# Reordering of the attention pipeline's output stage and of its ending for the last two images

A Trainium2 kernel in raw Bass, reviewed for correctness before it was run.

## The reference

~~~python
import numpy as np
import jax
import jax.numpy as jnp
def _softmax(x, axis=-1):
    return jax.nn.softmax(x, axis=axis)
def _gelu(x):
    return jax.nn.gelu(x, approximate=True)
def _silu(x):
    return jax.nn.silu(x)
def _sigmoid(x):
    return jax.nn.sigmoid(x)
def _layernorm(x, axis=-1, eps=1e-05):
    m = jnp.mean(x, axis=axis, keepdims=True)
    v = jnp.var(x, axis=axis, keepdims=True)
    return (x - m) / jnp.sqrt(v + eps)
def _scatter_add(tgt, idx, src, axis=0):
    return tgt.at[idx].add(src)
def _segment_sum(src, seg, n):
    return jax.ops.segment_sum(src, seg, n)
kernel_name = 'mk_conv_preact_d2_conv_nhwc256_r2_291665'
def setup_inputs(seed: int=0):
    np.random.seed(seed)
    _w = jnp.asarray
    def _rec_inputs():
        import jax
        import jax.numpy as jnp
        _gk = jax.random.key(seed)
        x = 7.22e-05 + 1 * jax.random.normal(jax.random.fold_in(_gk, 1), (32, 32, 32, 128), jnp.float32)
        return x
    x = _rec_inputs()
    def _L0_conv_setup():
        import jax, jax.numpy as jnp
        import numpy as np
        B, V, H, CIN, S = (32, 32, 32, 128, 128)
        key = jax.random.key(seed)
        k1, k2 = jax.random.split(key)
        x = jax.random.normal(k1, (B, V, H, CIN), dtype=jnp.float32)
        accumulators = jax.random.uniform(k2, (V, H, CIN, S), dtype=jnp.float32, minval=0.1, maxval=1.1)
        return {'x': x, 'accumulators': accumulators}
    _L0_conv_all = _L0_conv_setup()
    _L0_conv_in = {k: v for k, v in _L0_conv_all.items() if k in ('accumulators',)}
    del _L0_conv_all
    def _L1_conv_setup():
        import jax, jax.numpy as jnp
        import numpy as np
        NEG_SLOPE = 0.01
        LN_EPS = 1e-05
        L2_EPS = 1e-12
        key = jax.random.key(seed)
        ks = jax.random.split(key, 8)
        B, T, N, C = (16, 32, 32, 128)
        local_feat = jax.random.normal(ks[0], (B, T, N, C), dtype=jnp.float32)
        global_feat = jax.random.normal(ks[1], (B, C), dtype=jnp.float32)
        pos = jax.random.normal(ks[2], (B, T * N, 3), dtype=jnp.float32)
        adj_w = jax.random.normal(ks[3], (C, C), dtype=jnp.float32) * (1.0 / np.sqrt(C))
        affine_w = jax.random.normal(ks[4], (C, C), dtype=jnp.float32) * np.sqrt(2.0 / C)
        affine_b = jnp.zeros((C,), dtype=jnp.float32)
        ln_g = jnp.ones((C,), dtype=jnp.float32)
        ln_b = jnp.zeros((C,), dtype=jnp.float32)
        return {'local_feat': local_feat, 'global_feat': global_feat, 'pos': pos, 'adj_w': adj_w, 'affine_w': affine_w, 'affine_b': affine_b, 'ln_g': ln_g, 'ln_b': ln_b}
    _L1_conv_all = _L1_conv_setup()
    _L1_conv_in = {k: v for k, v in _L1_conv_all.items() if k in ('global_feat', 'pos', 'adj_w', 'affine_w', 'affine_b', 'ln_g', 'ln_b')}
    del _L1_conv_all
    return {'x': x, 'L0_conv_accumulators': _L0_conv_in['accumulators'], 'L1_conv_global_feat': _L1_conv_in['global_feat'], 'L1_conv_pos': _L1_conv_in['pos'], 'L1_conv_adj_w': _L1_conv_in['adj_w'], 'L1_conv_affine_w': _L1_conv_in['affine_w'], 'L1_conv_affine_b': _L1_conv_in['affine_b'], 'L1_conv_ln_g': _L1_conv_in['ln_g'], 'L1_conv_ln_b': _L1_conv_in['ln_b']}
def reference(x, L0_conv_accumulators, L1_conv_global_feat, L1_conv_pos, L1_conv_adj_w, L1_conv_affine_w, L1_conv_affine_b, L1_conv_ln_g, L1_conv_ln_b):
    import jax
    import jax.numpy as jnp
    def _L0_conv_ref(x, accumulators):
        import jax, jax.numpy as jnp
        import numpy as np
        B, V, H, CIN, S = (32, 32, 32, 128, 128)
        log_w = jax.nn.log_softmax(jnp.log(accumulators), axis=2)
        xs = jnp.transpose(x, (1, 2, 0, 3))
        x_max = jnp.max(xs, axis=-1, keepdims=True)
        w_max = jnp.max(log_w, axis=2, keepdims=True)
        prod = jnp.einsum('vhbk,vhks->vhbs', jnp.exp(xs - x_max), jnp.exp(log_w - w_max))
        out_scopes_first = jnp.log(prod) + x_max + w_max
        return jnp.transpose(out_scopes_first, (2, 0, 1, 3))
    def _L1_conv_ref(local_feat, global_feat, pos, adj_w, affine_w, affine_b, ln_g, ln_b):
        import jax, jax.numpy as jnp
        import numpy as np
        NEG_SLOPE = 0.01
        LN_EPS = 1e-05
        L2_EPS = 1e-12
        B, T, N, C = local_feat.shape
        x = local_feat.reshape(B, T * N, C)
        nrm = jnp.sqrt(jnp.sum(x * x, axis=-1, keepdims=True))
        nf = x / jnp.maximum(nrm, L2_EPS)
        A = jnp.einsum('bnc,cd,bmd->bnm', nf, adj_w, nf)
        A = 5.0 * (A - jnp.max(A, axis=-1, keepdims=True))
        A = jax.nn.softmax(A, axis=-1)
        h = jnp.einsum('bmc,dc->bmd', x, affine_w) + affine_b
        h = jnp.einsum('bnm,bmc->bnc', A, h)
        mu = jnp.mean(h, axis=-1, keepdims=True)
        var = jnp.mean(jnp.square(h - mu), axis=-1, keepdims=True)
        h = (h - mu) / jnp.sqrt(var + LN_EPS) * ln_g + ln_b
        h = jnp.where(h >= 0, h, NEG_SLOPE * h)
        return h.reshape(B, T, N, C)
    def _gn(v, G=32, eps=1e-05):
        B_, H_, W_, C_ = v.shape
        g = v.reshape(B_, H_, W_, G, C_ // G)
        m = jnp.mean(g, axis=(1, 2, 4), keepdims=True)
        s = jnp.var(g, axis=(1, 2, 4), keepdims=True)
        return ((g - m) / jnp.sqrt(s + eps)).reshape(v.shape)
    def _ln_c(v, eps=1e-06):
        m = jnp.mean(v, axis=-1, keepdims=True)
        s = jnp.var(v, axis=-1, keepdims=True)
        return (v - m) / jnp.sqrt(s + eps)
    def _ln_t(v, eps=1e-05):
        m = jnp.mean(v, axis=-1, keepdims=True)
        s = jnp.var(v, axis=-1, keepdims=True)
        return (v - m) / jnp.sqrt(s + eps)
    def _to_tokens(v):
        B_, H_, W_, C_ = v.shape
        return v.reshape(B_, H_ * W_, C_)
    def _from_tokens(t, like):
        return t.reshape(like.shape)
    x = x + _L0_conv_ref(_gn(x), L0_conv_accumulators)
    x = x + _L1_conv_ref(_gn(x), L1_conv_global_feat, L1_conv_pos, L1_conv_adj_w, L1_conv_affine_w, L1_conv_affine_b, L1_conv_ln_g, L1_conv_ln_b)
    return x
_drawn_inputs = setup_inputs
def setup_inputs(seed=0):
    import zlib
    import numpy as np
    out = dict(_drawn_inputs(seed))
    spreads = {'L1_conv_affine_b': (0.0, 0.1), 'L1_conv_ln_g': (1.0, 0.2), 'L1_conv_ln_b': (0.0, 0.1)}
    factors = {}
    for name, (base, spread) in spreads.items():
        noise = np.random.default_rng([zlib.crc32(name.encode()), seed]).standard_normal(out[name].shape)
        drawn = base * np.exp(spread * noise) if base else spread * noise
        out[name] = jnp.asarray(drawn.astype(out[name].dtype))
    for name, factor in factors.items():
        out[name] = (out[name] * factor).astype(out[name].dtype)
    return out
~~~

## The kernel before

This version passed the check below.

Parts that the change does not touch are left out, as marked.

~~~python
from contextlib import ExitStack
import concourse.bass as bass
import numpy as np
from concourse import mybir
F32 = mybir.dt.float32
F32R = mybir.dt.float32r
I32 = mybir.dt.int32
ALU = mybir.AluOpType
ACT = mybir.ActivationFunctionType
AX = mybir.AxisListType
P = 128
B = 32
NPOS = 1024
C = 128
G = 32
GC = C // G
GN_EPS, LN_EPS, NORM_MIN, SLOPE, SHARP = 1e-5, 1e-5, 1e-12, 0.01, 5.0
LIMIT = 24.0
KAPPA = LN_EPS**0.5
Q = 4
CJ = 4
CP = Q * CJ
NCH = NPOS // CP
GP = 128
GCH = GP // CP
NGR = NPOS // GP
WS = 4
LOADS = 16
IPL = B // LOADS
PIECES = (2, 4)
NS = 12
BATCHES = ((0, 0, 16), (0, 16, 26), (0, 26, 32), (1, 0, 4), (1, 4, 32))
TT = NPOS // P
HW = NPOS // 2
HT = TT // 2
UN = 2 * TT
RING = 4
LAG = 4
PAIR_ROOM = (1, 5)
AWAY = 7
BACK = 10
CAST = (3, 7, 11, 14)
QR = NPOS // Q
QH = HW // Q
def casts_before(g):
    return (g // UN) * len(CAST) + sum(k < g % UN for k in CAST)
def build(nc, x, acc, adj_w, aff_w, aff_b, ln_g, ln_b, out, norm_rows, factor_rows):
    ctx = ExitStack()
    with ctx:
        def sem(name):
            return ctx.enter_context(nc.semaphore(name))
        def sb(name, shape, dt=F32, c=ctx):
            return c.enter_context(nc.sbuf_tensor(name, shape, dt))
        X = sb("X", [P, B, NPOS])
# ... lines 55 to 64 left out
        RS = sb("RS", [P, B])
        NB = sb("NB", [P, B])
# ... lines 67 to 75 left out
        LL = sb("LL", [P, 2, 2, CJ * C], c=l0)
        tmp = ExitStack()
        H = sb("H", [P, P], c=tmp)
# ... lines 79 to 86 left out
        ET = sb("ET", [P, 2, B, GP], c=l0)
# ... lines 88 to 92 left out
        NU = sb("NU", [P, NPOS], c=l1)
        ZB = sb("ZB", [P, NPOS], c=l1)
        SQ = sb("SQ", [P, NPOS], c=l1)
# ... lines 96 to 110 left out
        ZT = [ZB[:, :], room[0]]
# ... lines 112 to 118 left out
        GT = OpF[:, :, :].rearrange("p t c -> p (t c)")
        hh_tiles, hl_tiles = [t[:, :, :, :].rearrange("p s t c -> p (s t) c") for t in (hh, hl)]
        PS = ctx.enter_context(nc.psum_tensor("PS", [P, 8, 512], F32))
        TR = [PS[:, i, :] for i in (4, 5)]
        SETUP = PS[:, 7, :]
        SL = [PS[:, i, :] for i in range(RING)]
        OO = [PS[:, i, :] for i in (4, 5)]
# ... lines 126 to 164 left out
        uTl_ready = sem("uTl_ready")
        values_made = sem("values_made")
        hf_ready = sem("hf_ready")
        hh_ready = sem("hh_ready")
        hl_ready = sem("hl_ready")
        logits_ready = sem("logits_ready")
        weights_ready = sem("weights_ready")
        weights_cast = sem("weights_cast")
        weights_split = sem("weights_split")
        attended = sem("attended")
        output_taken = sem("output_taken")
        q_made = sem("q_made")
        q_roots = sem("q_roots")
        q_steps = sem("q_steps")
        rq_loaded = sem("rq_loaded")
        output_weighted = sem("output_weighted")
        output_centred = sem("output_centred")
        affine_done = sem("affine_done")
        leaky_done = sem("leaky_done")
        residual_added = sem("residual_added")
        last_steps = sem("last_steps")
        last_spread = sem("last_spread")
        last_centred = sem("last_centred")
        stored = sem("stored")
        g_pe = sem("g_pe")
        g_act = sem("g_act")
        g_dve = sem("g_dve")
        g_dma = sem("g_dma")
        NCONST = 9
        block = ctx.enter_context(nc.Block())
        def sums_of(i):
            return W1 if i == 4 else W0
        def norms_of(b):
            return OO[0] if b == 1 else W0
        LAST = 7
        last_out, last_sq = [pairs[(B - 1) % 2][:, t, HW:2 * HW] for t in (0, 1)]
        last_y = SQ[:, HW:2 * HW]
        def half(e):
            return slice(e * HW, (e + 1) * HW)
        def uslot(b, e):
            return e * (1 + b % 2)
        def hslot(b, e):
            return 2 * (b % 2) + e
        def place(b):
            return b if b < B - AWAY else b - (B - AWAY)
        def width(b):
            return NPOS if b < B - 1 else HW
        def out_of(b):
            return pairs[b % 2][:, 0, 0:width(b)]
        def fac_of(b):
            return pairs[b % 2][:, 1, 0:width(b)]
        def means_of(b):
            return NU[:, :] if b < B - 1 else SQ[:, 0:HW]
        def rows_of(b):
            return qms if b < B - 1 else last_qms
        def moments_of(b):
            return W1 if b < B - 1 else W0
        def broadcast(row):
            return row.unsqueeze(1).broadcast_to([1, P, row.shape[-1]])
        GD_TILE, GA_TILE, GP_TILE = 3, 1, 3
        GD_PREP, GA_PREP, GP_PREP = 18, 3, 5
        GD_FIN, GA_FIN, GP_FIN = 10, 2, 2
        GD = GD_PREP + TT * GD_TILE + 2 * GD_FIN
        GA = GA_PREP + TT * GA_TILE + 2 * GA_FIN
        GPE = GP_PREP + TT * GP_TILE + 2 * GP_FIN
        GM = 16 * (Q + 2)
        @block.sync
        def _(sp):
# ... lines 233 to 245 left out
                sp.dma_start(out[B - AWAY + i, :, :], room[i]).then_inc(spilled[i], 16)
            def put_rn(b):
                sp.wait_ge(n2_steps, 3 * (b + 1))
                sp.dma_start(norm_rows[b, :].rearrange("(q n) -> q n", q=Q), n2y[0:P:32, :]).then_inc(n2_kept, 16)
            def load_rn(b):
                sp.wait_ge(n2_kept, 16 * b)
                sp.wait_ge(nTl_ready, b)
                sp.dma_start(SQ[:, :], norm_rows[b:b + 1, :].broadcast_to([P, NPOS])).then_inc(rn_loaded, 16)
            def put_rq(b):
                sp.wait_ge(q_steps, 4 * (b + 1))
                sp.dma_start(factor_rows[b, :, 0:width(b)].rearrange("t (q n) -> q t n", q=Q), rows_of(b)[0:P:32, :, :])\
                    .then_inc(q_kept, 16)
            def load_rq(b):
                sp.wait_ge(q_kept, 16 * (b + 1))
                if b == B - 1:
                    sp.wait_ge(nTl_ready, B)
                elif b:
                    sp.wait_ge(output_centred, b)
                else:
                    sp.wait_ge(stat_steps, 5 * NS)
                sp.dma_start(fac_of(b), factor_rows[b, 1:2, 0:width(b)].broadcast_to([P, width(b)])).then_inc(rq_loaded, 16)
                sp.dma_start(means_of(b), factor_rows[b, 0:1, 0:width(b)].broadcast_to([P, width(b)])).then_inc(rq_loaded, 16)
            def store(b):
                sp.wait_ge(residual_added, b + 1)
                sp.dma_start(out[b, :, 0:width(b)], X[:, place(b), 0:width(b)]).then_inc(stored, 16)
            def bring_back(i):
                sp.dma_start(X[:, i, :], out[B - AWAY + i, :, :]).then_inc(returned, 16)
            def attention():
                sp.wait_ge(x_added, NCH)
                for i in range(AWAY):
                    spill(i)
                for b in range(-2, B + 2):
                    if b >= 2:
                        store(b - 2)
                    if 1 <= b < B:
                        put_rq(b - 1)
                    if 1 <= b + 2 < B:
                        put_rn(b + 2)
                    if 1 <= b < B:
                        load_rq(b - 1)
                    if 1 <= b + 2 < B:
                        load_rn(b + 2)
                    if BACK <= b < BACK + AWAY:
                        sp.wait_ge(stored, 16 * (BACK - 1))
                        sp.wait_ge(spilled[b - BACK], 16)
                        bring_back(b - BACK)
                    if b == B - 1:
# ... lines 293 to 315 left out
        def _(pool):
# ... lines 317 to 345 left out
                                   ALU.subtract).then_inc(nTl_ready, 1)
            def lower(hl_, hf_, hh_):
                return pool.tensor_tensor(hl_.rearrange("p t c -> p (t c)"), hf_,
                                          hh_.rearrange("p t c -> p (t c)").bitcast(F32), ALU.subtract)
            def values_lower(b):
                pool.wait_ge(hh_ready, 2 * (b + 1))
                s = HT * hslot(b, 0)
                lower(hl_tiles[:, s:s + TT, :], room[3], hh_tiles[:, s:s + TT, :]).then_inc(hl_ready, 2)
            def first_values_lower(e):
                pool.wait_ge(hh_ready, e + 1)
                lower(hl[:, e, :, :], hf[:, e, :], hh[:, e, :, :]).then_inc(hl_ready, 1)
            def scale_output(b):
                pool.wait_ge(rq_loaded, 32 * (b + 1))
                pool.tensor_tensor(fac_of(b), out_of(b), fac_of(b), ALU.mult).then_inc(output_weighted, 1)
                pool.wait_ge(output_weighted, b + 1)
                pool.tensor_tensor(fac_of(b), fac_of(b), means_of(b), ALU.subtract).then_inc(output_centred, 1)
            def add_residual(b):
                pool.wait_ge(leaky_done, b + 1)
                xv = X[:, place(b), :]
                pool.tensor_tensor(xv, xv, out_of(b), ALU.add).then_inc(residual_added, 1)
            def attention():
                for e in (0, 1):
                    first_values_lower(e)
                for b in range(B + 1):
                    if b + 1 < B:
                        unit_tokens(b + 1)
                        tokens_lower(b + 1)
                    if b >= 2:
                        add_residual(b - 2)
                    if b + 1 < B:
                        values_lower(b + 1)
                    if b:
                        scale_output(b - 1)
            pool.wait_ge(flag_ready, 1)
            bounded = pool.value_load(flag[0:1, 0:1], min_val=0, max_val=1)
            with pool.If(bounded == 1):
                attention()
            with pool.Else():
                pool.wait_ge(stat_steps, 5 * NS)
        @block.scalar
        def _(act):
            act.preload_act_table_set("natural_log_exp_and_others")
            act.wait_ge(setup_products, 3)
            act.activation(squares[:, :], SETUP[:, 2 * C:3 * C], ACT.Square, accum_out=col[:, :]).then_inc(gram_squared, 1)
            def roots(i):
                _, lo, hi = BATCHES[i]
                act.wait_ge(stat_steps, NS * i + 8)
                act.activation(yr[:, lo:hi], vv[:, lo:hi], ACT.Ln).then_inc(stat_roots, 1)
                act.wait_ge(stat_roots, 2 * i + 1)
                act.activation(yr[:, lo:hi], yr[:, lo:hi], ACT.Exp, scale=-0.5).then_inc(stat_roots, 1)
            def exps(g, images):
                for b in images:
                    act.activation(ET[:, g % 2, b, :], X[:, b, g * GP:(g + 1) * GP], ACT.Exp,
                                   bias=NB[:, b:b + 1], scale=RS[:, b:b + 1]).then_inc(exps_ready, 1)
            def logs(c):
                act.wait_ge(products_ready, c + 1)
                if c >= 2:
# ... lines 403 to 411 left out
            for c in range(NCH):
                g, i = divmod(c, GCH)
                if g + 1 < NGR:
                    if i == 0 and g:
                        act.wait_ge(products_ready, GCH * g)
                    exps(g + 1, range(i * per, (i + 1) * per))
                logs(c)
            def token_squares(b):
                if b == 0:
                    act.wait_ge(stat_steps, 4 * NS)
                elif b == 1:
                    act.wait_ge(spilled[0], 16)
                    act.wait_ge(away_read, 1)
                else:
                    if b == BATCHES[3][2]:
                        act.wait_ge(stat_steps, 5 * NS)
# ... lines 428 to 445 left out
            def queries_upper(b, e):
                act.wait_ge(queries_made, 2 * b + e + 1)
                if b and e == 0:
                    act.wait_ge(logits_ready, UN * (b - 1) + TT)
                act.activation(uTh[:, uslot(b, e), :], W0, ACT.Copy).then_inc(uTh_ready, 1)
# ... lines 451 to 470 left out
            def take_output(b, e):
                act.wait_ge(attended, UN * b + (e + 1) * TT)
                if b >= 2:
                    act.wait_ge(residual_added, b - 1)
                elif e == 0:
                    for i in (0, 1):
# ... lines 477 to 479 left out
            def deviation_roots(b):
                w = width(b) // Q
                act.wait_ge(q_made, b + 1)
                if b:
                    act.wait_ge(q_steps, 4 * b)
                else:
                    act.wait_ge(spilled[4], 16)
                act.activation(qa[:, 0:w], moments_of(b)[:, w:2 * w], ACT.Ln).then_inc(q_roots, 1)
# ... lines 488 to 491 left out
                    act.wait_ge(q_kept, 16 * b)
                act.activation(rows_of(b)[:, 1, :], qa[:, 0:w], ACT.Exp, scale=-0.5).then_inc(q_roots, 1)
            def affine(b):
                act.wait_ge(output_centred, b + 1)
                act.activation(out_of(b), fac_of(b), ACT.Identity, bias=lbc[:, :], scale=gcol[:, :]).then_inc(affine_done, 1)
            def first_upper():
                act.wait_ge(first_half[0], 1)
                act.activation(nTh[:, 0, half(0)], SQ[:, half(0)], ACT.Copy).then_inc(first_half[1], 1)
                act.wait_ge(nT_ready, 1)
                act.activation(nTh[:, 0, half(1)], SQ[:, half(1)], ACT.Copy).then_inc(nTh_ready, 1)
            def opening():
                roots(3)
                token_squares(0)
                token_squares(1)
                norm_roots(0)
                first_upper()
                norm_roots(1)
                queries_upper(0, 0)
                first_values_upper(0)
            def closing():
                act.wait_ge(attended, UN * B)
                act.activation(last_sq, OO[1], ACT.Square).then_inc(output_taken, 1)
                act.activation(last_out, OO[1], ACT.Copy).then_inc(output_taken, 1)
                act.wait_ge(last_spread, 1)
                act.wait_ge(nTl_ready, B)
                act.activation(last_y, SL[0], ACT.Ln).then_inc(last_steps, 1)
                act.wait_ge(last_steps, 1)
                act.activation(last_y, last_y, ACT.Exp, scale=-0.5).then_inc(last_steps, 1)
                act.wait_ge(last_centred, 2)
                act.activation(last_out, last_sq, ACT.Identity, bias=lbc[:, :], scale=gcol[:, :]).then_inc(affine_done, 1)
                affine(B - 1)
            def attention():
                opening()
                for b in range(B):
                    for k in range(UN):
                        if b < B:
                            weights(b, k)
                        if b == 0:
                            if k == 0:
                                queries_upper(0, 1)
                            if k == 1:
                                first_values_upper(1)
                            if k == 2:
                                token_squares(2)
                            if k == 14:
                                roots(4)
                        if k == 3 and b:
                            take_output(b - 1, 1)
                        if k == 5 and b + 1 < B:
                            tokens_upper(b + 1)
                        if k == 6 and b >= 2:
                            affine(b - 2)
                        if k == 7 and b + 1 < B:
                            values_upper(b + 1)
                        if k == (8 if b < B - 1 else 6) and b:
                            deviation_roots(b - 1)
                        if k == 8 and b + 2 < B:
                            norm_roots(b + 2)
                        if k == 9 and b + 1 < B:
                            queries_upper(b + 1, 0)
                        if k == (14 if b else 10) and b + 3 < B:
                            token_squares(b + 3)
                        if k == 12 and b + 1 < B:
                            queries_upper(b + 1, 1)
                        if k == (12 if b < B - 1 else 11):
                            take_output(b, 0)
                        if k == 13 and b == B - 1:
                            affine(b - 1)
                        if k == 14 and b == B - 1:
                            deviation_roots(b)
                closing()
            def general():
                roots(3)
                roots(4)
                act.wait_ge(stat_steps, 5 * NS)
                with act.Fori(0, B) as b:
                    d, p, a = b * GD, b * GPE, b * GA
                    act.wait_ge(g_dve, d + 1)
                    act.activation(SQ[:, :], ZB[:, :], ACT.Square).then_inc(g_act, 1)
                    act.wait_ge(g_dve, d + 2)
                    act.activation(n2a[:, :], n2x[:, :], ACT.Ln).then_inc(g_act, 1)
                    act.wait_ge(g_act, a + 2)
                    act.activation(n2y[:, :], n2a[:, :], ACT.Exp, scale=-0.5).then_inc(g_act, 1)
                    for t in range(TT):
                        act.wait_ge(g_dve, d + (GD_PREP + t * GD_TILE + 2))
                        act.activation(ZB[:, :], PS[:, 0:2, :].rearrange("p a c -> p (a c)"), ACT.Exp,
                                       bias=gnm[:, :], scale=SHARP).then_inc(g_act, 1)
                    for e in (0, 1):
                        at = GP_PREP + TT * GP_TILE + e * GP_FIN
                        act.wait_ge(g_pe, p + (at + 1))
                        act.activation(ga, W1, ACT.Ln).then_inc(g_act, 1)
# ... lines 583 to 591 left out
        def _(dve):
            dve.wait_ge(params_loaded, 16 * 5)
            dve.wait_ge(consts_made, NCONST)
            dve.tensor_scalar(bB[:, :], ident[:, :], 0.0, bcol[:, :], ALU.mult, ALU.add).then_inc(setup_steps, 1)
            dve.tensor_copy(Whi[:, :], adj_sb[:, :]).then_inc(setup_steps, 1)
            dve.wait_ge(setup_steps, 2)
            dve.tensor_tensor(Wlo[:, :], adj_sb[:, :], Whi[:, :].bitcast(F32), ALU.subtract).then_inc(setup_steps, 1)
            dve.wait_ge(setup_products, 2)
            dve.tensor_copy(Ac[:, :], SETUP[:, 0:C]).then_inc(setup_steps, 1)
            dve.tensor_scalar(b1[:, :], SETUP[:, C:2 * C], KAPPA, None, ALU.add).then_inc(setup_steps, 1)
            dve.wait_ge(bound_summed, 1)
            dve.tensor_scalar(flag[0:1, 0:1], SETUP[0:1, 3 * C:3 * C + 1], SHARP**4, LIMIT**4, ALU.mult, ALU.is_le)\
# ... lines 604 to 618 left out
            def batch_sums(i):
                _, lo, hi = BATCHES[i]
                dve.wait_ge(stat_pieces, i + 1)
                if i:
                    dve.wait_ge(stat_sums, 2 * i)
                dve.tensor_reduce(gsum[:, lo:hi], parts(i)[:, :, :, :, 1], AX.XY, ALU.add).then_inc(stat_steps, 1)
            def batch_squares(i, away=False):
                turn, lo, hi = BATCHES[i]
# ... lines 627 to 639 left out
                dve.wait_ge(stat_steps, at + 4)
                dve.tensor_reduce(gvar[:, lo:hi], d, AX.XY, ALU.add).then_inc(stat_steps, 1)
                dve.tensor_reduce(gsum[:, lo:hi], parts(i)[:, :, :, :, 2], AX.XY, ALU.add).then_inc(stat_steps, 1)
                dve.wait_ge(stat_steps, at + 6)
                dve.scalar_tensor_tensor(out=gsum[:, lo:hi], in0=gvar[:, lo:hi], scalar=float(NPOS // (2 * pieces)),
                                         in1=gsum[:, lo:hi], op0=ALU.mult, op1=ALU.add).then_inc(stat_steps, 1)
            def batch_variances(i):
                _, lo, hi = BATCHES[i]
                dve.wait_ge(stat_sums, 2 * i + 2)
                dve.tensor_scalar(vv[:, lo:hi], sums_of(i)[:, B + lo:B + hi], 1.0 / (NPOS * GC), GN_EPS, ALU.mult, ALU.add)\
                    .then_inc(stat_steps, 1)
            def batch_scales(i):
# ... lines 652 to 659 left out
                dve.wait_ge(stat_steps, at + 10)
                dve.scalar_tensor_tensor(out=RS[:, lo:hi], in0=a, scalar=1.5, in1=y, op0=ALU.add, op1=ALU.mult)\
                    .then_inc(stat_steps, 1)
                dve.wait_ge(stat_steps, at + 11)
# ... lines 664 to 686 left out
            def add_logs(c):
                dve.wait_ge(transposed, c + 1)
                xc = X[:, :, c * CP:(c + 1) * CP].rearrange("p b (q j) -> p b q j", j=CJ)
                dve.tensor_tensor(xc, TR[c % 2].rearrange("p (j q b) -> p b q j", j=CJ, q=Q), xc, ALU.add)\
                    .then_inc(x_added, 1)
                m, i = divmod(c, per)
# ... lines 693 to 714 left out
            def tokens(b):
                dve.wait_ge(n2_made, b + 1)
                dve.tensor_scalar(ZT[b % 2], X[:, place(b), :], RS[:, b:b + 1], NB[:, b:b + 1], ALU.mult, ALU.add)\
                    .then_inc(z_ready, 1)
            def clamp(b):
                dve.wait_ge(n2_made, b + 1)
                dve.tensor_scalar(n2x[:, :], norms_of(b)[:, 0:QR], NORM_MIN**2, None, ALU.max).then_inc(n2_clamped, 1)
            def inverse_norms(b):
# ... lines 723 to 727 left out
                dve.wait_ge(n2_steps, 3 * b + 2)
                dve.scalar_tensor_tensor(out=n2y[:, :], in0=n2a[:, :], scalar=1.5, in1=n2y[:, :], op0=ALU.add,
                                         op1=ALU.mult).then_inc(n2_steps, 1)
            def queries_lower(b, e):
# ... lines 732 to 734 left out
            def values_full(b):
                dve.wait_ge(values_made, 2 * (b + 1))
                dve.wait_ge(hl_ready, 2 * b)
                dve.tensor_tensor(room[3].rearrange("p (t c) -> p t c", c=C),
                                  PS[:, 6:8, :].rearrange("p e (t c) -> p (e t) c", c=C),
                                  b1[:, :].unsqueeze(1).broadcast_to([P, TT, C]), ALU.add).then_inc(hf_ready, 2)
            def first_values_full(e):
                dve.wait_ge(values_made, e + 1)
                if e == 0:
                    dve.wait_ge(spilled[3], 16)
                dve.tensor_tensor(hf[:, e, :].rearrange("p (t c) -> p t c", c=C), W1.rearrange("p (t c) -> p t c", c=C),
                                  b1[:, :].unsqueeze(1).broadcast_to([P, HT, C]), ALU.add).then_inc(hf_ready, 1)
            def weights(b, k):
                g = UN * b + k
# ... lines 749 to 757 left out
            def inverse_deviations(b):
# ... lines 759 to 766 left out
                dve.wait_ge(q_steps, 4 * b + 2)
                dve.scalar_tensor_tensor(out=y, in0=v, scalar=1.5, in1=y, op0=ALU.add,
                                         op1=ALU.mult).then_inc(q_steps, 1)
                dve.wait_ge(q_steps, 4 * b + 3)
                dve.tensor_tensor(rows_of(b)[:, 0, :], m[:, 0:w], y, ALU.mult).then_inc(q_steps, 1)
            def leaky(b):
                dve.wait_ge(affine_done, b + 1)
                dve.scalar_tensor_tensor(out=out_of(b), in0=out_of(b), scalar=SLOPE, in1=out_of(b), op0=ALU.mult,
                                         op1=ALU.max).then_inc(leaky_done, 1)
            def first_tokens():
# ... lines 777 to 779 left out
                    dve.wait_ge(first_spread, e + 1)
                    dve.tensor_tensor(SQ[:, half(e)], SL[e], ZT[0][:, half(e)], ALU.mult)\
                        .then_inc((first_half[0], nT_ready)[e], 1)
            def first_tokens_lower():
                for e in (0, 1):
                    dve.wait_ge((first_half[1], nTh_ready)[e], 1)
                    dve.tensor_tensor(nTl[:, 0, half(e)], SQ[:, half(e)], nTh[:, 0, half(e)].bitcast(F32), ALU.subtract)\
                        .then_inc((first_half[2], nTl_ready)[e], 1)
            def opening():
                first_statistics()
                last_pieces(4, 9)
                clamp(0)
                tokens(0)
                inverse_norms(0)
                clamp(1)
                last_pieces(9, 14)
                first_tokens()
                first_tokens_lower()
                inverse_norms(1)
                queries_lower(0, 0)
                tokens(1)
                first_values_full(0)
            def closing():
                dve.wait_ge(last_spread, 2)
                dve.tensor_tensor(last_out, last_out, SL[1], ALU.subtract).then_inc(last_centred, 1)
                dve.wait_ge(last_steps, 2)
                dve.scalar_tensor_tensor(out=SL[0], in0=SL[0], scalar=-0.5, in1=last_y, op0=ALU.mult, op1=ALU.mult)\
                    .then_inc(last_steps, 1)
                dve.wait_ge(last_steps, 3)
                dve.tensor_tensor(SL[0], SL[0], last_y, ALU.mult).then_inc(last_steps, 1)
                dve.wait_ge(last_steps, 4)
                dve.scalar_tensor_tensor(out=last_y, in0=SL[0], scalar=1.5, in1=last_y, op0=ALU.add, op1=ALU.mult)\
                    .then_inc(last_steps, 1)
                dve.wait_ge(last_steps, 5)
                dve.wait_ge(last_centred, 1)
                dve.tensor_tensor(last_sq, last_out, last_y, ALU.mult).then_inc(last_centred, 1)
                dve.wait_ge(affine_done, B)
                dve.scalar_tensor_tensor(out=last_out, in0=last_out, scalar=SLOPE, in1=last_out, op0=ALU.mult,
                                         op1=ALU.max).then_inc(last_steps, 1)
                dve.wait_ge(last_steps, 6)
                xv = X[:, place(B - 1), half(1)]
                dve.tensor_tensor(xv, xv, last_out, ALU.add).then_inc(last_steps, 1)
                dve.wait_ge(affine_done, B + 1)
                dve.scalar_tensor_tensor(out=out_of(B - 1), in0=out_of(B - 1), scalar=SLOPE, in1=out_of(B - 1),
                                         op0=ALU.mult, op1=ALU.max).then_inc(leaky_done, 1)
                dve.wait_ge(leaky_done, B)
                xv = X[:, place(B - 1), half(0)]
                dve.tensor_tensor(xv, xv, out_of(B - 1), ALU.add).then_inc(residual_added, 1)
            def attention():
                opening()
                for b in range(B):
                    for k in range(UN):
                        if b < B:
                            weights(b, k)
                        if b == 0:
                            if k == 0:
                                queries_lower(0, 1)
                            if k == 1:
                                first_values_full(1)
                            if 4 <= k < 9:
                                done = last_pieces(8 + 2 * k, min(10 + 2 * k, B - AWAY))
                            if k == 8:
                                done.then_inc(stat_pieces, 1)
                            if k == 10:
                                batch_sums(4)
                            if k == 11:
                                batch_squares(4, away=True)
                            if k == 13:
                                batch_variances(4)
                            if k == 15:
                                batch_scales(4)
                        if k == 7 and b >= 2:
                            leaky(b - 2)
                        if k == (4 if b else 5) and b + 1 < B:
                            values_full(b + 1)
                        if k == 7 and b + 2 < B:
                            clamp(b + 2)
                            tokens(b + 2)
                        if k == 9 and b + 1 < B:
                            queries_lower(b + 1, 0)
                        if k == (9 if b < B - 1 else 7) and b:
                            inverse_deviations(b - 1)
                        if k == 10 and b + 2 < B:
                            inverse_norms(b + 2)
                        if k == 12 and b + 1 < B:
                            queries_lower(b + 1, 1)
                        if k == 14 and b == B - 1:
                            leaky(b - 1)
                            inverse_deviations(b)
                closing()
            def general():
                with dve.Fori(0, B) as b:
                    d, p, a = b * GD, b * GPE, b * GA
                    xb = X[:, bass.ds(b, 1), :].rearrange("c o n -> c (o n)")
                    def step(i):
                        dve.wait_ge(g_dve, d + i)
                    dve.tensor_scalar(ZB[:, :], xb, RS[:, bass.ds(b, 1)], NB[:, bass.ds(b, 1)], ALU.mult, ALU.add)\
                        .then_inc(g_dve, 1)
                    dve.wait_ge(g_pe, p + 1)
                    dve.tensor_scalar(n2x[:, :], W1[:, 0:QR], NORM_MIN**2, None, ALU.max).then_inc(g_dve, 1)
                    dve.wait_ge(g_act, a + 3)
                    dve.scalar_tensor_tensor(out=n2a[:, :], in0=n2x[:, :], scalar=-0.5, in1=n2y[:, :], op0=ALU.mult,
                                             op1=ALU.mult).then_inc(g_dve, 1)
                    step(3)
                    dve.tensor_tensor(n2a[:, :], n2a[:, :], n2y[:, :], ALU.mult).then_inc(g_dve, 1)
                    step(4)
                    dve.scalar_tensor_tensor(out=n2y[:, :], in0=n2a[:, :], scalar=1.5, in1=n2y[:, :], op0=ALU.add,
                                             op1=ALU.mult).then_inc(g_dve, 1)
                    dve.wait_ge(g_dma, b * GM + 16 * Q)
                    dve.tensor_tensor(GT, ZB[:, :], SQ[:, :], ALU.mult).then_inc(g_dve, 1)
                    step(6)
# ... lines 891 to 900 left out
                    for e, w in ((0, W0), (1, W1)):
                        v = w.rearrange("p (t c) -> p t c", c=C)
                        dve.tensor_tensor(v, v, b1[:, :].unsqueeze(1).broadcast_to([P, HT, C]), ALU.add)\
                            .then_inc(g_dve, 1)
                        step(13 + 3 * e)
# ... lines 906 to 917 left out
                    for e in (0, 1):
# ... lines 919 to 928 left out
                        step(at + 4)
                        dve.scalar_tensor_tensor(out=gy, in0=ga, scalar=1.5, in1=gy, op0=ALU.add,
                                                 op1=ALU.mult).then_inc(g_dve, 1)
                        dve.wait_ge(g_pe, p + (pt + 2))
# ... lines 933 to 935 left out
                        step(at + 7)
                        dve.tensor_scalar(F[:, :], F[:, :], gcol[:, :], lbc[:, :], ALU.mult, ALU.add).then_inc(g_dve, 1)
                        step(at + 8)
                        dve.scalar_tensor_tensor(out=F[:, :], in0=F[:, :], scalar=SLOPE, in1=F[:, :], op0=ALU.mult,
                                                 op1=ALU.max).then_inc(g_dve, 1)
                        step(at + 9)
                        xv = X[:, bass.ds(b, 1), half(e)].rearrange("c o n -> c (o n)")
                        dve.tensor_tensor(xv, xv, F[:, :], ALU.add).then_inc(g_dve, 1)
            dve.wait_ge(flag_ready, 1)
            bounded = dve.value_load(flag[0:1, 0:1], min_val=0, max_val=1)
# ... lines 946 to 957 left out
        def _(pe):
# ... lines 959 to 1042 left out
            def queries(b, e):
# ... lines 1044 to 1046 left out
                elif b == 0:
                    pe.wait_ge(first_half[2], 1)
                else:
                    pe.wait_ge(nTl_ready, b + 1)
                    if b + 1 < B:
                        pe.wait_ge(n2_clamped, b + 2)
                    else:
                        pe.wait_ge(hf_ready, 2 * (b + 1))
                h = half(e)
                three(W0, Whi[:, :], Wlo[:, :], nTh[:, b % 2, h], nTl[:, b % 2, h]).then_inc(queries_made, 1)
            def first_values(e):
                if e:
                    pe.wait_ge(hf_ready, 1)
                else:
                    pe.wait_ge(z_ready, 1)
                values_into(W1, ZT[0], e).then_inc(values_made, 1)
            def values(b):
# ... lines 1064 to 1067 left out
                elif b == 2:
                    pe.wait_ge(stat_steps, 4 * NS + 8)
                else:
                    pe.wait_ge(hf_ready, 2)
                for e in (0, 1):
# ... lines 1073 to 1084 left out
            def attend(g):
                b, k = divmod(g, UN)
                e, m = divmod(k, TT)
                if m == 0 and b:
                    pe.wait_ge(output_taken, 2 * (2 * (b - 1) + e + 1))
                elif g == 0:
                    pe.wait_ge(n2_clamped, 2)
                if k % HT == 0 and k < TT:
                    pe.wait_ge(hl_ready, 2 * b + k // HT + 1)
                pe.wait_ge(weights_split, g + 1)
# ... lines 1095 to 1097 left out
            def moments(b):
                if b == B - 1:
                    pe.wait_ge(output_taken, 4 * b + 2)
                    pe.wait_ge(uTl_ready, 2 * B)
                else:
                    pe.wait_ge(output_taken, 4 * (b + 1))
                    if b + 2 < B:
                        pe.wait_ge(hf_ready, 2 * (b + 3))
                    else:
                        pe.wait_ge(q_steps, 4 * b)
                moments_into(moments_of(b), pairs[b % 2], width(b) // Q).then_inc(q_made, 1)
# ... lines 1109 to 1124 left out
            def attention():
                opening()
                for b in range(B):
                    for k in range(UN):
# ... lines 1129 to 1133 left out
                        if b == 0:
# ... lines 1135 to 1141 left out
                            if k == 15:
                                sum_groups(4, 1)
                        if k == (4 if b else 5) and b + 1 < B:
                            values(b + 1)
                        if k == 7 and b + 2 < B:
                            norms(b + 2)
                        if k == (7 if b < B - 1 else 5) and b:
                            moments(b - 1)
                        if k == 9 and b + 1 < B:
                            queries(b + 1, 0)
                        if k == 12 and b + 1 < B:
                            queries(b + 1, 1)
                        if k == 14 and b == B - 1:
                            moments(b)
                closing()
# ... lines 1157 to 1208 left out
def kernel(x, L0_conv_accumulators, L1_conv_global_feat, L1_conv_pos, L1_conv_adj_w, L1_conv_affine_w,
# ... lines 1210 to 1223 left out
    ins = [nc.dram_tensor(k, v.shape, F32, kind="ExternalInput").ap() for k, v in arrays.items()]
    out = nc.dram_tensor("out", (B, C, NPOS), F32, kind="ExternalOutput").ap()
    norm_rows = nc.dram_tensor("norm_rows", (B, NPOS), F32, kind="Internal").ap()
    factor_rows = nc.dram_tensor("factor_rows", (B, 2, NPOS), F32, kind="Internal").ap()
# ... lines 1228 to 1231 left out
~~~

## The change

The change starts the output affine, leaky and residual work of image `b - 2` earlier in each trip and delays `tokens(b + 2)` to step 11, which spreads the ScalarE and VectorE load. For the last images, the affine and leaky of image `B - 2` move into the closing section. Pool scales image `B - 1` before it adds the residual of `B - 2`, so the critical last image no longer waits behind the previous one. The last half-image gets its own semaphore, `last_added`, because its residual is no longer ordered after Pool's last residual.

~~~diff
--- before.py
+++ after.py
@@ -184,8 +184,9 @@
         residual_added = sem("residual_added")
         last_steps = sem("last_steps")
         last_spread = sem("last_spread")
         last_centred = sem("last_centred")
+        last_added = sem("last_added")
         stored = sem("stored")
         g_pe = sem("g_pe")
         g_act = sem("g_act")
         g_dve = sem("g_dve")
@@ -265,9 +266,12 @@
                     sp.wait_ge(stat_steps, 5 * NS)
                 sp.dma_start(fac_of(b), factor_rows[b, 1:2, 0:width(b)].broadcast_to([P, width(b)])).then_inc(rq_loaded, 16)
                 sp.dma_start(means_of(b), factor_rows[b, 0:1, 0:width(b)].broadcast_to([P, width(b)])).then_inc(rq_loaded, 16)
             def store(b):
-                sp.wait_ge(residual_added, b + 1)
+                if b < B - 1:
+                    sp.wait_ge(residual_added, b + 1)
+                else:
+                    sp.wait_ge(last_added, 1)
                 sp.dma_start(out[b, :, 0:width(b)], X[:, place(b), 0:width(b)]).then_inc(stored, 16)
             def bring_back(i):
                 sp.dma_start(X[:, i, :], out[B - AWAY + i, :, :]).then_inc(returned, 16)
             def attention():
@@ -365,9 +369,9 @@
                 pool.tensor_tensor(xv, xv, out_of(b), ALU.add).then_inc(residual_added, 1)
             def attention():
                 for e in (0, 1):
                     first_values_lower(e)
-                for b in range(B + 1):
+                for b in range(B):
                     if b + 1 < B:
                         unit_tokens(b + 1)
                         tokens_lower(b + 1)
                     if b >= 2:
@@ -375,8 +379,10 @@
                     if b + 1 < B:
                         values_lower(b + 1)
                     if b:
                         scale_output(b - 1)
+                scale_output(B - 1)
+                add_residual(B - 2)
             pool.wait_ge(flag_ready, 1)
             bounded = pool.value_load(flag[0:1, 0:1], min_val=0, max_val=1)
             with pool.If(bounded == 1):
                 attention()
@@ -511,8 +517,9 @@
             def closing():
                 act.wait_ge(attended, UN * B)
                 act.activation(last_sq, OO[1], ACT.Square).then_inc(output_taken, 1)
                 act.activation(last_out, OO[1], ACT.Copy).then_inc(output_taken, 1)
+                affine(B - 2)
                 act.wait_ge(last_spread, 1)
                 act.wait_ge(nTl_ready, B)
                 act.activation(last_y, SL[0], ACT.Ln).then_inc(last_steps, 1)
                 act.wait_ge(last_steps, 1)
@@ -534,14 +541,14 @@
                             if k == 2:
                                 token_squares(2)
                             if k == 14:
                                 roots(4)
+                        if k == 3 and b >= 2:
+                            affine(b - 2)
                         if k == 3 and b:
                             take_output(b - 1, 1)
                         if k == 5 and b + 1 < B:
                             tokens_upper(b + 1)
-                        if k == 6 and b >= 2:
-                            affine(b - 2)
                         if k == 7 and b + 1 < B:
                             values_upper(b + 1)
                         if k == (8 if b < B - 1 else 6) and b:
                             deviation_roots(b - 1)
@@ -554,10 +561,8 @@
                         if k == 12 and b + 1 < B:
                             queries_upper(b + 1, 1)
                         if k == (12 if b < B - 1 else 11):
                             take_output(b, 0)
-                        if k == 13 and b == B - 1:
-                            affine(b - 1)
                         if k == 14 and b == B - 1:
                             deviation_roots(b)
                 closing()
             def general():
@@ -799,8 +804,9 @@
                 queries_lower(0, 0)
                 tokens(1)
                 first_values_full(0)
             def closing():
+                leaky(B - 2)
                 dve.wait_ge(last_spread, 2)
                 dve.tensor_tensor(last_out, last_out, SL[1], ALU.subtract).then_inc(last_centred, 1)
                 dve.wait_ge(last_steps, 2)
                 dve.scalar_tensor_tensor(out=SL[0], in0=SL[0], scalar=-0.5, in1=last_y, op0=ALU.mult, op1=ALU.mult)\
@@ -823,9 +829,9 @@
                 dve.scalar_tensor_tensor(out=out_of(B - 1), in0=out_of(B - 1), scalar=SLOPE, in1=out_of(B - 1),
                                          op0=ALU.mult, op1=ALU.max).then_inc(leaky_done, 1)
                 dve.wait_ge(leaky_done, B)
                 xv = X[:, place(B - 1), half(0)]
-                dve.tensor_tensor(xv, xv, out_of(B - 1), ALU.add).then_inc(residual_added, 1)
+                dve.tensor_tensor(xv, xv, out_of(B - 1), ALU.add).then_inc(last_added, 1)
             def attention():
                 opening()
                 for b in range(B):
                     for k in range(UN):
@@ -847,14 +853,15 @@
                             if k == 13:
                                 batch_variances(4)
                             if k == 15:
                                 batch_scales(4)
-                        if k == 7 and b >= 2:
+                        if k == 4 and b >= 2:
                             leaky(b - 2)
                         if k == (4 if b else 5) and b + 1 < B:
                             values_full(b + 1)
                         if k == 7 and b + 2 < B:
                             clamp(b + 2)
+                        if k == 11 and b + 2 < B:
                             tokens(b + 2)
                         if k == 9 and b + 1 < B:
                             queries_lower(b + 1, 0)
                         if k == (9 if b < B - 1 else 7) and b:
@@ -863,9 +870,8 @@
                             inverse_norms(b + 2)
                         if k == 12 and b + 1 < B:
                             queries_lower(b + 1, 1)
                         if k == 14 and b == B - 1:
-                            leaky(b - 1)
                             inverse_deviations(b)
                 closing()
             def general():
                 with dve.Fori(0, B) as b:
~~~

## The check

The check is the build for the chip, then a run in the instruction-level simulator with its race detector on. The run must end, and the outputs must be finite and agree with the reference within bounds. The ways it can end:

A. it passes
B. a data race: two accesses to the same memory (SBUF, PSUM or DRAM) that nothing orders, a PSUM bank conflict among them
C. a semaphore race: a wait that different increments can meet, or an increment or clear that is not ordered with a wait and can change what the wait sees
D. deadlock or hang: instructions wait on each other for ever, whether the build finds the cycle, the simulator stops, or the run times out
E. NaN or inf turns up in an output or on the way
F. wrong values: finite, but they differ from the reference by more than the check allows
G. a read of memory that was never written or still holds another tile's data, or an access out of bounds
H. the build refuses the kernel: no space, an operand or instruction that the hardware rules do not allow, or a check of the builder such as low-precision accumulation
I. the chip stops the program with an error

## The review, before the run

**Least trusted place: `rq_loaded` for the last two images.** Each `load_rq(b)` starts two DMAs on `rq_loaded`, +16 each. Pool's `scale_output(b)` waits for `32 * (b + 1)`. Here that count relies on the next pair starting after Pool has passed its wait.

- For 1 ≤ b < B-1, `sp.wait_ge(output_centred, b)` gives that order.
- For b = B-1 the branch is `sp.wait_ge(nTl_ready, B)`. That comes from `tokens_lower(B-1)` in Pool trip 30, before `scale_output(B-2)` in trip 31. It orders `SQ` and says nothing about `rq_loaded`.

In the old version the order came indirectly:
- At b = 31, k = 14, VectorE ran `leaky(b - 1)` before `inverse_deviations(b)`.
- `leaky(30)` waits for `affine(30)`, which waits for `output_centred` ≥ 31. Pool had therefore passed `rq_loaded` ≥ 992.
- Only then could `q_steps` reach 128, releasing `put_rq(31)`, then `q_kept` 512, then `load_rq(31)`.

The change moves `affine(B - 2)` and `leaky(B - 2)` into the two `closing()` functions, after `deviation_roots(31)` and `inverse_deviations(31)`. The chain to `load_rq(31)` is now `take_output(31, 0)`, `moments(31)`, `deviation_roots(31)`, `inverse_deviations(31)`, `put_rq(31)`. None of these waits for `output_centred` ≥ 31 or reads image 30's loaded factors.

SP itself never waits on `rq_loaded`. So `load_rq(30)` and `load_rq(31)` may be in flight together while Pool waits for 992. Increments of the later pair can fill that count before the factors or means of image 30 have landed.

The Trainium skill's "DMA: Bandwidth & Descriptors" says DMAs of one issuing engine do not complete in FIFO order, and that two in flight on one semaphore can satisfy a wait early. In likely timing, the image-30 load finishes well before step 14, so values would probably be right. A checker of order would still object. The kernel is strict elsewhere: it has one `spilled[i]` per spill, and `stored` is waited for at exactly the 9 stores issued.

**Second doubt: `tokens(b + 2)` now follows `inverse_norms(b + 2)`.** `rn_loaded` used to imply that `ZT[b % 2]` was written; it no longer does. Pool's `unit_tokens` body is not shown and must wait on `z_ready` itself. PE's `values(b + 2)` comes a trip later, behind `weights_split`, which VectorE's later steps most likely produce.

**Deadlock.**
- `affine(b-2)` at ScalarE k = 3 needs Pool trip b-1. That trip needs VectorE k = 9 and k = 10 and ScalarE k = 7 of trip b-1, all earlier.
- VectorE's `leaky(b-2)` at k = 4 needs only ScalarE k = 3.
- `scale_output(31)` before `add_residual(30)` is sound if SP loads image 31 before `store(30)`. The partly hidden `if b == B - 1:` block stands before that store.
- In closing, ScalarE's `affine(30)` does not depend on VectorE's closing.

**Counts.**
- `affine_done`: 31 after `affine(30)`, 32 after the last half, 33 after `affine(31)`. The waits `B - 1`, `B` and `B + 1` match.
- `leaky_done`: 31, then 32, all from VectorE.
- `residual_added`: Pool alone, up to 31. The visible waits reach at most 31, in `store(30)`.
- `last_added`: one increment, one wait.

**Buffers.**
- `pairs[0]` holds image 30 and is not reused.
- `pairs[1]` is free of image 29, because `take_output(31, 0)` waits for `residual_added` ≥ 30.
- `NU` serves image 30 and `SQ[:, 0:HW]` serves image 31.
- `fac_of(31)` is overwritten only after `moments(31)` has read it.
- X slots 5 and 6 are stored after their own residuals.
- The PSUM banks keep their users and waits.

**Numerics and build.** Every operation keeps its operands, shapes and dtypes; only order changes. The build gains one semaphore.

Chances: A 0.21, B 0.11, C 0.59, D 0.05, E 0.01, F 0.01, G 0.01, H 0.01, I 0.00.

Forecast: C.

## The result

The version failed with a semaphore race.

~~~text
SemaphoreRace: SP (I-643) increments semaphore 178:rq_loaded from 992 to 1008 and is not ordered after Pool (I-1258)'s wait for it >= 992, which can be met by SP (I-637) (incremented it to 976), SP (I-638) (incremented it to 992) and also by SP (I-638) (incremented it to 992) and this update: on hardware the wait may pass after either.
~~~

## The repair

A later version passed the same check. Against the failing version:

~~~diff
--- before.py
+++ after.py
@@ -171,18 +171,19 @@
         weights_ready = sem("weights_ready")
         weights_cast = sem("weights_cast")
         weights_split = sem("weights_split")
         attended = sem("attended")
         output_taken = sem("output_taken")
         q_made = sem("q_made")
         q_roots = sem("q_roots")
         q_steps = sem("q_steps")
         rq_loaded = sem("rq_loaded")
+        last_rq_loaded = sem("last_rq_loaded")
         output_weighted = sem("output_weighted")
         output_centred = sem("output_centred")
         affine_done = sem("affine_done")
         leaky_done = sem("leaky_done")
         residual_added = sem("residual_added")
         last_steps = sem("last_steps")
         last_spread = sem("last_spread")
         last_centred = sem("last_centred")
         last_added = sem("last_added")
@@ -258,20 +259,21 @@
                     .then_inc(q_kept, 16)
             def load_rq(b):
                 sp.wait_ge(q_kept, 16 * (b + 1))
                 if b == B - 1:
                     sp.wait_ge(nTl_ready, B)
                 elif b:
                     sp.wait_ge(output_centred, b)
                 else:
                     sp.wait_ge(stat_steps, 5 * NS)
-                sp.dma_start(fac_of(b), factor_rows[b, 1:2, 0:width(b)].broadcast_to([P, width(b)])).then_inc(rq_loaded, 16)
-                sp.dma_start(means_of(b), factor_rows[b, 0:1, 0:width(b)].broadcast_to([P, width(b)])).then_inc(rq_loaded, 16)
+                loaded = rq_loaded if b < B - 1 else last_rq_loaded
+                sp.dma_start(fac_of(b), factor_rows[b, 1:2, 0:width(b)].broadcast_to([P, width(b)])).then_inc(loaded, 16)
+                sp.dma_start(means_of(b), factor_rows[b, 0:1, 0:width(b)].broadcast_to([P, width(b)])).then_inc(loaded, 16)
             def store(b):
                 if b < B - 1:
                     sp.wait_ge(residual_added, b + 1)
                 else:
                     sp.wait_ge(last_added, 1)
                 sp.dma_start(out[b, :, 0:width(b)], X[:, place(b), 0:width(b)]).then_inc(stored, 16)
             def bring_back(i):
                 sp.dma_start(X[:, i, :], out[B - AWAY + i, :, :]).then_inc(returned, 16)
             def attention():
@@ -353,19 +355,22 @@
                                           hh_.rearrange("p t c -> p (t c)").bitcast(F32), ALU.subtract)
             def values_lower(b):
                 pool.wait_ge(hh_ready, 2 * (b + 1))
                 s = HT * hslot(b, 0)
                 lower(hl_tiles[:, s:s + TT, :], room[3], hh_tiles[:, s:s + TT, :]).then_inc(hl_ready, 2)
             def first_values_lower(e):
                 pool.wait_ge(hh_ready, e + 1)
                 lower(hl[:, e, :, :], hf[:, e, :], hh[:, e, :, :]).then_inc(hl_ready, 1)
             def scale_output(b):
-                pool.wait_ge(rq_loaded, 32 * (b + 1))
+                if b < B - 1:
+                    pool.wait_ge(rq_loaded, 32 * (b + 1))
+                else:
+                    pool.wait_ge(last_rq_loaded, 32)
                 pool.tensor_tensor(fac_of(b), out_of(b), fac_of(b), ALU.mult).then_inc(output_weighted, 1)
                 pool.wait_ge(output_weighted, b + 1)
                 pool.tensor_tensor(fac_of(b), fac_of(b), means_of(b), ALU.subtract).then_inc(output_centred, 1)
             def add_residual(b):
                 pool.wait_ge(leaky_done, b + 1)
                 xv = X[:, place(b), :]
                 pool.tensor_tensor(xv, xv, out_of(b), ALU.add).then_inc(residual_added, 1)
             def attention():
                 for e in (0, 1):
@@ -848,25 +853,25 @@
                                 done.then_inc(stat_pieces, 1)
                             if k == 10:
                                 batch_sums(4)
                             if k == 11:
                                 batch_squares(4, away=True)
                             if k == 13:
                                 batch_variances(4)
                             if k == 15:
                                 batch_scales(4)
-                        if k == 4 and b >= 2:
+                        if k == 5 and b >= 2:
                             leaky(b - 2)
                         if k == (4 if b else 5) and b + 1 < B:
                             values_full(b + 1)
                         if k == 7 and b + 2 < B:
                             clamp(b + 2)
-                        if k == 11 and b + 2 < B:
+                        if k == (13 if b else 11) and b + 2 < B:
                             tokens(b + 2)
                         if k == 9 and b + 1 < B:
                             queries_lower(b + 1, 0)
                         if k == (9 if b < B - 1 else 7) and b:
                             inverse_deviations(b - 1)
                         if k == 10 and b + 2 < B:
                             inverse_norms(b + 2)
                         if k == 12 and b + 1 < B:
                             queries_lower(b + 1, 1)
~~~

## Which parts matter

Each of these was run through the same check:

- the repair without its part at lines 857 to 857 (from `if k == 4 and b >= 2:`) of the failing version: passed the check
- the repair without its part at lines 863 to 863 (from `if k == 11 and b + 2 < B:`) of the failing version: passed the check
- the repair without its part at lines 362 to 362 (from `pool.wait_ge(rq_loaded, 32 * (b + 1))`) of the failing version: deadlocked ("DeadlockException: Deadlock detected! / simulate(): machine quiescent with 11 timeline(s) still parked — deadlock: /   core 0 I-1262: parked on SemWait { wait: SyncWait { sync_type: semaphore, id: 178, ant_name: Some("rq_loaded"), wait_mode: sem_ge_imm, wait_value: Some(1024), wait_reg: None }, receive_overhead_ns: 35 }")
- only the part of the repair at lines 180 to 180 (from `output_weighted = sem("output_weighted")`) of the failing version: failed with a semaphore race, as before
- only the part of the repair at lines 857 to 857 (from `if k == 4 and b >= 2:`) of the failing version: failed with a semaphore race, as before
- only the part of the repair at lines 863 to 863 (from `if k == 11 and b + 2 < B:`) of the failing version: failed with a semaphore race, as before

## Why

**The fault.** Each `load_rq(b)` starts two DMAs with `.then_inc(rq_loaded, 16)`, so every image adds 32. Pool's `scale_output(b)` waits with `pool.wait_ge(rq_loaded, 32 * (b + 1))`. Such a running count is sound only if the next pair's increments cannot help to meet that wait; here this rested on starting the next pair after Pool has passed it.

For images 1 to 30, `sp.wait_ge(output_centred, b)` gives that order, because `output_centred` reaches `b` only after `scale_output(b - 1)`. For image 31 the branch `if b == B - 1:` waits on `nTl_ready` instead. That count comes from Pool's `tokens_lower(31)` in trip 30, before `scale_output(30)` in trip 31.

Before the change, the order came through other engines:

- ScalarE ran `affine(b - 1)` at `k == 13` of the last trip, behind `act.wait_ge(output_centred, b + 1)`, that is 31. `deviation_roots(31)` followed on the same engine at `k == 14`.
- VectorE ran `leaky(b - 1)`, which waits for that affine, just before `inverse_deviations(31)`.
- `put_rq(31)` waits for `q_steps` 128, which needs `inverse_deviations(31)`. `load_rq(31)` then waits for `q_kept` 512.

So `load_rq(31)` could not start until Pool had passed its wait for image 30. The change moved `affine(B - 2)` and `leaky(B - 2)` into the `closing()` functions, after both deviation steps. This removed both paths.

**The message.** The loads of images 0 to 30 bring `rq_loaded` to 31 × 32 = 992. The last pair raises it to 976 (I-637) and 992 (I-638). Pool's wait for 992 is the one in `scale_output(30)`. I-643, from 992 to 1008, is the first load of image 31. Nothing orders it after that wait, so its increments can help to meet the wait.

**What repairs it.** Image 31 gets its own semaphore. `loaded = rq_loaded if b < B - 1 else last_rq_loaded` sends its increments there, and `scale_output(B - 1)` waits for `last_rq_loaded` 32. Now only image 30's pair can complete 992, and only image 31's pair can complete 32.

This is a cure, not a silencing. The two loads may still overlap, but they use different memory: `pairs[0]` and `NU` for image 30, `pairs[1]` and `SQ[:, 0:HW]` for image 31.

The declaration alone left the race as before. The increment and the wait must move together. Without the part at line 362 the run deadlocked. In Pool's code `scale_output(B - 1)` stands before `add_residual(B - 2)`, and Pool parks at the former on `rq_loaded` 1024. No instruction is left to raise the semaphore past 992, because SP's loads of image 31 now raise `last_rq_loaded`. The redirected loads without the rest were not run.

**What has nothing to do with it.** Neither moving `leaky` to `k == 5` nor moving `tokens` to `13 if b else 11` is needed by itself. The repair passed without either one, and either one alone left the race. Leaving out both at once was not run.

A different repair would make `load_rq(B - 1)` also wait for `output_centred` 31, as images 1 to 30 wait for their own `b`. That would give up some overlap; not run.

**Not settled.** No run shows wrong values in the failing version. SP's call of `load_rq(31)` lies in lines left out, so its exact place there is inferred.

## On a chip

It could do harm, though probably rarely: the Trainium skill's "DMA: Bandwidth & Descriptors" reports that two DMAs in flight on one semaphore can satisfy a wait early, and that stale data was read on trn2 for this reason. Here Pool could multiply image 30's output by factors, or subtract means, that had not fully landed. By the code, several pipeline steps and a DMA write separate the two loads, so the harm needs a very late load of image 30; no chip run is shown.

## The review in hindsight

The review chose C and named the semaphore, the two images and the wait for 992. The step that decided it was to ask what each branch of `load_rq` orders: for image 31, `nTl_ready` "orders `SQ` and says nothing about `rq_loaded`". It then traced the old indirect order and saw that moving `affine(B - 2)` and `leaky(B - 2)` had cut it.

Two small gaps remain. It gave the old order only through VectorE's `leaky(b - 1)`. ScalarE's own program order, `affine(b - 1)` at `k == 13` before `deviation_roots(b)` at `k == 14`, supplied it as well, and the change removed that too. It also stated "SP itself never waits on `rq_loaded`" as fact although parts of SP's code were left out; the result does not contradict it.

Its second doubt, that `tokens(b + 2)` now follows `inverse_norms(b + 2)`, was not a fault: the repair passed with `tokens` still at `k == 11`.

## What to carry to other kernels

When a step is moved later, list every wait it performed and ask which DMA issue was ordered by that wait through other engines, above all where one trip has its own branch of waits. For a DMA semaphore that counts up over trips, show that the next DMA's increments cannot help to meet any earlier wait on it, for example because that DMA starts after the wait has passed; otherwise consider a semaphore of its own for the overlapping transfer, and check that the two transfers use different memory. Move the increments and the wait to the new semaphore together, since here moving the increments without the wait deadlocked.
